# A change to a kernel

A Trainium2 kernel in raw Bass. Each change is traced through the code before it is run; then its result is given, and at the end why.

## The inputs

The reference program's inputs, by name, type and shape:

~~~text
x: float32 [8, 512, 256]
ctx_1024: float32 [8, 512, 256]
mask_Bx1xS2_bf1: bool [8, 1, 512]
L0_xattn_Wk: float32 [256, 256]
L0_xattn_bk: float32 [256]
L0_xattn_Wv: float32 [256, 256]
L0_xattn_bv: float32 [256]
L0_xattn_Wq: float32 [256, 256]
L0_xattn_bq: float32 [256]
L0_xattn_Wo: float32 [256, 256]
L0_xattn_bo: float32 [256]
L0_ffn_ln1_g: float32 [256]
L0_ffn_ln1_b: float32 [256]
L0_ffn_ln2_g: float32 [256]
L0_ffn_ln2_b: float32 [256]
L0_ffn_w_qkv: float32 [256, 768]
L0_ffn_w_o: float32 [256, 256]
L0_ffn_w_gate: float32 [256, 8]
L0_ffn_w1: float32 [8, 256, 1024]
L0_ffn_b1: float32 [8, 1024]
L0_ffn_w2: float32 [8, 1024, 256]
L0_ffn_b2: float32 [8, 256]
L1_xattn_Wq: float32 [256, 256]
L1_xattn_bq: float32 [256]
L1_xattn_Wk: float32 [256, 256]
L1_xattn_bk: float32 [256]
L1_xattn_Wv: float32 [256, 256]
L1_xattn_bv: float32 [256]
L1_ffn_w_gate: int32 [768, 256]
L1_ffn_w_up: int32 [768, 256]
L1_ffn_w_down: int32 [256, 768]
~~~

## The kernel

This version passes the check below. Parts that the changes do not touch are left out, as marked.

~~~python
import math
import numpy as np
import concourse.bass as bass
from concourse import mybir
from contextlib import ExitStack
F32 = mybir.dt.float32
BF16 = mybir.dt.bfloat16
I32 = mybir.dt.int32
U8 = mybir.dt.uint8
U32 = mybir.dt.uint32
F16 = mybir.dt.float16
ALU = mybir.AluOpType
# ... lines 13 to 15 left out
P = 128
B, S, D = 8, 512, 256
TT = S // P
# ... lines 19 to 21 left out
GH = 4
NG = H // GH
G_ALL = B * NG
EPS = 1e-5
NEG = -1e30
E_N, FF = 8, 1024
# ... lines 28 to 50 left out
class Ctx:
    def __init__(self, nc, tag, stack):
        self.nc, self.tag, self.stack, self.sems = nc, tag, stack, []
    def sb(self, name, shape, dt=F32):
        return self.stack.enter_context(self.nc.sbuf_tensor(f"{self.tag}_{name}", shape, dt))
    def ps(self, name, shape, dt=F32):
        return self.stack.enter_context(self.nc.psum_tensor(f"{self.tag}_{name}", shape, dt))
# ... lines 58 to 85 left out
NSC = 1024.0
PRODUCTS = ((0, 0), (0, 1), (1, 0))
LOW, HIGH = 1, 0
# ... lines 89 to 97 left out
def wide(pe, bank, w16, which, u, src):
    i = 0
    for wp, xp in PRODUCTS:
        for d in range(DC):
            last = pe.matmul(bank, w16[:, wp, d, which, u * P:(u + 1) * P], src[:, xp, d, :],
# ... lines 103 to 105 left out
def tall(pe, out, src, w16, which, t):
    i = 0
    for xp, wp in PRODUCTS:
        for d in range(DC):
            last = pe.matmul(out, src[:, xp, d, t * P:(t + 1) * P], w16[:, wp, d, which, :],
# ... lines 111 to 113 left out
def transposes(pe, psT, src, ident):
    for t in range(TT):
        for d in range(DC):
            last = pe.transpose(psT[:, d * S + t * P:d * S + (t + 1) * P], src[:, t, d * P:(d + 1) * P], ident)
    return last
KK, QQ, VV = 0, 1, 2
KROWS = 3 * HD
EROWS = KROWS + 3
RT = 64
SLOTS = 4
NHB = 2 * B
class Heads:
    def __init__(self, nc, stack, arena):
        self.k = [arena.take([P, GH, S], F16) for _ in range(SLOTS)]
        self.q = [arena.take([P, GH, S], F16) for _ in range(SLOTS)]
        self.ident, self.identh = arena.take([P, P]), arena.take([P, P], F16)
        self.idm, self.cmq, self.cmk = (arena.take([P, 3, P], F16) for _ in range(3))
        self.in_ = [stack.enter_context(nc.semaphore(f"heads_in{s}")) for s in range(SLOTS)]
    def load(self, sp, hb, e, qk, mask):
        s, b, blk, at = hb % SLOTS, hb // 2, hb % 2, e * RT
        src = qk[b].rearrange("k r (u d e h) s -> k r u e d (h s)", u=DC, e=2, h=GH)
        for kq, tile, first, mid, second in ((KK, self.k[s], LOW, HD, HIGH), (QQ, self.q[s], HIGH, 2 * HD, LOW)):
            for part, lo, hi in ((first, 0, mid), (second, mid, KROWS)):
                run = src[kq, part, blk, e]
                if hi - lo > HD:
                    run = run.unsqueeze(0).to_broadcast([2, HD, GH * S])
                sp.dma_start(tile[at + lo:at + hi].rearrange("p h n -> p (h n)"), run).then_inc(self.in_[s], 16)
        if mask is not None:
# ... lines 142 to 148 stand in the diff
    ctx = [c.sb(f"ctx{p}", [P, 2, DC, S], F16) for p in range(2)]
    yT = c.sb("yT", [P, 2, DC, S], F16)
    wf = c.sb("wf", [P, DC, 3, D])
    bk, bq, bv = c.sb("bk", [P, DC]), c.sb("bq", [P, DC]), c.sb("bv", [P, 2, D])
    stats = [c.sb(f"stats{p}", [P, TT, 6]) for p in range(2)]
    mv = [c.sb(f"mv{p}", [P, TT, 2]) for p in range(2)]
    va, norm, power = c.sb("va", [P, B, TT]), c.sb("norm", [P, B, 2, TT]), c.sb("power", [P, TT])
    ident = heads.ident
    m8, row = c.sb("m8", [B, S], U8), c.sb("row", [B, S], F16)
    psT = c.ps("psT", [P, DC * S])
    psK, psQ, psV = ([c.ps(f"{n}{k}", [P, S]) for k in range(2)] for n in ("psK", "psQ", "psV"))
    const_in, w_in, m_in, m_out = c.sem("const_in"), c.sem("w_in"), c.sem("m_in"), c.sem("m_out")
    x_in, c_in, qk_out = ([c.sem(f"{n}{p}") for p in range(2)] for n in ("x_in", "c_in", "qk_out"))
    (set_done, m_ready, wh_ready, wl_ready, bias_ready, ch_ready, ctx_ready, x_read, var_ready, va_ready, rstd_ready,
     nmr_ready, y_ready, t_ps, yh_ready, yT_ready, k_ps, kh_ready, kl_ready, q_ps, qh_ready, ql_ready, v_ps,
     v_free) = (
        c.sem(n) for n in ("set_done", "m_ready", "wh_ready", "wl_ready", "bias_ready", "ch_ready", "ctx_ready",
                           "x_read", "var_ready", "va_ready", "rstd_ready", "nmr_ready", "y_ready", "t_ps",
                           "yh_ready", "yT_ready", "k_ps", "kh_ready", "kl_ready", "q_ps", "qh_ready", "ql_ready",
                           "v_ps", "v_free"))
    QS, KS = WS16 * YS4, WS16
    CONSTS = 7 + SLOTS
    with nc.Block() as block:
        @block.sync
        def _(sp):
            def load(n):
                if n >= 2:
                    sp.wait_ge(y_ready, n - 1)
                sp.dma_start(xin[n % 2][:], scr["x_src"][n].rearrange("(t p) d -> p t d", p=P)
                             ).then_inc(x_in[n % 2], 16)
                if n >= 2:
                    sp.wait_ge(ctx_ready, n - 1)
                sp.dma_start(cin[n % 2][:], scr["c_src"][n].rearrange("(c p) s -> p c s", p=P)
                             ).then_inc(c_in[n % 2], 16)
            sp.dma_start(xin[0][:], scr["x_src"][0].rearrange("(t p) d -> p t d", p=P)).then_inc(x_in[0], 16)
            for k, name in enumerate(("wk", "wq", "wv")):
                sp.dma_start(wf[:, :, k, :], w[name]).then_inc(w_in, 16)
            sp.dma_start(cin[0][:], scr["c_src"][0].rearrange("(c p) s -> p c s", p=P)).then_inc(c_in[0], 16)
            load(1)
            for tile, src in ((bk[:], w["bk"]), (bq[:], w["bq"]), (bv[:, 0, :], w["bv"]), (bv[:, 1, :], w["bv"])):
                sp.dma_start(tile, src).then_inc(const_in, 16)
            sp.dma_start(m8[:], w["mask"]).then_inc(m_in, 16)
            sp.wait_ge(m_ready, 1)
            sp.dma_start(scr["mask"], row[:]).then_inc(m_out, 16)
            for n in range(B):
                if n + 2 < B:
                    load(n + 2)
                for k, ready in ((KK, kl_ready), (QQ, ql_ready)):
                    sp.wait_ge(ready, DC * (n + 1))
                    sp.dma_start(scr["qk"][n, k].rearrange("r (u p) s -> p r u s", p=P), pk[n % 2][:, k]
                                 ).then_inc(qk_out[n % 2], 16)
                if 2 <= n < 2 + 2 * FIRST_LOADS:
# ... lines 201 to 204 left out
                    heads.load(sp, hb, n % 2, scr["qk"], scr["mask"])
# ... lines 206 to 208 left out
        def _(pool):
# ... lines 210 to 217 left out
            identity(pool, heads.identh, set_done, 4)
            pool.memset(v_view(vall)[:, :, :, HD], 1.0).then_inc(set_done, 1)
            pool.memset(vall[:, B * TT * VROW:], 0.0).then_inc(set_done, 1)
            for s in range(SLOTS):
                pool.memset(heads.k[s][:], NSC).then_inc(set_done, 1)
            for n in range(B):
                if n + 1 < B:
                    pool.wait_ge(ch_ready, n + 2)
                    pool.tensor_tensor(ctx[(n + 1) % 2][:, LOW], cin[(n + 1) % 2][:], ctx[(n + 1) % 2][:, HIGH],
                                       ALU.subtract).then_inc(ctx_ready, 1)
                if n + 2 < B:
                    inverse(n + 2)
                if n < SLOTS:
                    pool.memset(heads.q[n][:], MC).then_inc(set_done, 1)
        @block.vector
        def _(dve):
# ... lines 234 to 250 left out
            for d in range(DC):
                dve.wait_ge(wh_ready, d + 1)
                dve.scalar_tensor_tensor(out=w16[:, LOW, d].rearrange("p k m -> p (k m)"),
                                         in0=wf[:, d].rearrange("p k m -> p (k m)"), scalar=WS16,
                                         in1=w16[:, HIGH, d].rearrange("p k m -> p (k m)"), op0=ALU.mult,
                                         op1=ALU.subtract).then_inc(wl_ready, 1)
            offset(0)
            dve.wait_ge(ch_ready, 1)
            dve.tensor_tensor(ctx[0][:, LOW], cin[0][:], ctx[0][:, HIGH], ALU.subtract).then_inc(ctx_ready, 1)
# ... lines 260 to 264 left out
            dve.tensor_scalar(row[:], m8[:], 1.0, MC, ALU.subtract, ALU.mult).then_inc(m_ready, 1)
            offset(1)
            dve.wait_ge(bias_ready, 2)
            for n in range(B):
                par = n % 2
                dve.wait_ge(yh_ready, n + 1)
                dve.scalar_tensor_tensor(out=yT[:, LOW].rearrange("p c s -> p (c s)"), in0=psT[:], scalar=YS4,
                                         in1=yT[:, HIGH].rearrange("p c s -> p (c s)"), op0=ALU.mult,
                                         op1=ALU.subtract).then_inc(yT_ready, 1)
                for u in range(DC):
                    dve.wait_ge(kh_ready, n * DC + u + 1)
                    dve.scalar_tensor_tensor(out=pk[par][:, KK, LOW, u, :], in0=psK[u][:], scalar=bk[:, u:u + 1],
                                             in1=pk[par][:, KK, HIGH, u, :], op0=ALU.add, op1=ALU.subtract
# ... lines 278 to 286 left out
                for u in range(DC):
                    dve.wait_ge(qh_ready, n * DC + u + 1)
                    dve.scalar_tensor_tensor(out=pk[par][:, QQ, LOW, u, :], in0=psQ[u][:], scalar=bq[:, u:u + 1],
                                             in1=pk[par][:, QQ, HIGH, u, :], op0=ALU.add, op1=ALU.subtract
# ... lines 291 to 294 left out
        def _(act):
            def context_high(n):
# ... lines 297 to 299 left out
                act.copy(ctx[n % 2][:, HIGH], cin[n % 2][:]).then_inc(ch_ready, 1)
# ... lines 301 to 309 left out
            for d in range(DC):
                act.mul(w16[:, HIGH, d], wf[:, d], WS16).then_inc(wh_ready, 1)
# ... lines 312 to 314 left out
            for n in range(B):
# ... lines 316 to 319 left out
                act.mul(yT[:, HIGH].rearrange("p c s -> p (c s)"), psT[:], YS4).then_inc(yh_ready, 1)
                if n >= 2:
                    act.wait_ge(qk_out[par], 32 * (n // 2))
                for u in range(DC):
                    act.wait_ge(k_ps, n * DC + u + 1)
                    act.activation(pk[par][:, KK, HIGH, u, :], psK[u][:], ACT.Identity, bias=bk[:, u:u + 1]
# ... lines 326 to 329 left out
                for u in range(DC):
                    act.wait_ge(q_ps, n * DC + u + 1)
                    act.activation(pk[par][:, QQ, HIGH, u, :], psQ[u][:], ACT.Identity, bias=bq[:, u:u + 1]
# ... lines 333 to 358 left out
def phase_second(nc, c, w, scr, vall, oall, xall, norm, heads, pk, w16):
# ... lines 360 to 369 left out
    ident = heads.ident
# ... lines 371 to 388 left out
    with nc.Block() as block:
        @block.sync
        def _(sp):
            def load(n):
                if n >= 2:
                    sp.wait_ge(xo_ready, 2 * (n - 1))
                sp.dma_start(xin[n % 2][:], scr["x_src"][n].rearrange("(t p) d -> p t d", p=P)
                             ).then_inc(x_in[n % 2], 16)
            sp.dma_start(wo[:], w["wo"]).then_inc(wo_in, 16)
            sp.dma_start(bo[:], w["bo"]).then_inc(const_in, 16)
            load(0)
            sp.dma_start(lng[:], w["lng"]).then_inc(const_in, 16)
            sp.dma_start(lnb[:], w["lnb"]).then_inc(const_in, 16)
            load(1)
            for k, name in enumerate(("wk", "wq", "wv")):
                sp.dma_start(wf[:, :, k, :], w[name]).then_inc(w_in, 16)
            load(2)
            load(3)
            for n in range(B):
                if n + 4 < B:
                    load(n + 4)
                for k, ready in ((KK, kl_ready), (QQ, ql_ready)):
                    sp.wait_ge(ready, DC * (n + 1))
                    sp.dma_start(scr["qk"][n, k].rearrange("r (u p) s -> p r u s", p=P), pk[n % 2][:, k]
                                 ).then_inc(qk_out[n % 2], 16)
                if 2 <= n < 2 + 2 * FIRST_LOADS:
# ... lines 415 to 417 left out
                    heads.load(sp, hb, n % 2, scr["qk"], None)
# ... lines 419 to 421 left out
        def _(pool):
# ... lines 423 to 438 left out
            for n in range(B):
# ... lines 440 to 443 left out
                if n < SLOTS:
                    pool.memset(heads.q[n][:], 0.0).then_inc(q_set, 1)
        @block.vector
        def _(dve):
# ... lines 448 to 479 left out
            for d in range(DC):
                dve.wait_ge(wh_ready, d + 1)
                dve.scalar_tensor_tensor(out=w16[:, LOW, d].rearrange("p k m -> p (k m)"),
                                         in0=wf[:, d].rearrange("p k m -> p (k m)"), scalar=lng[:, d:d + 1],
                                         in1=w16[:, HIGH, d].rearrange("p k m -> p (k m)"), op0=ALU.mult,
                                         op1=ALU.subtract).then_inc(wl_ready, 1)
# ... lines 486 to 495 left out
            for n in range(B):
                par = n % 2
                dve.wait_ge(yh_ready, n + 1)
                dve.scalar_tensor_tensor(out=yT[:, LOW].rearrange("p c s -> p (c s)"), in0=psT[:], scalar=YS4,
                                         in1=yT[:, HIGH].rearrange("p c s -> p (c s)"), op0=ALU.mult,
                                         op1=ALU.subtract).then_inc(yT_ready, 1)
# ... lines 502 to 504 left out
                def low(k, psX, bias, high, done):
                    for u in range(DC):
                        dve.wait_ge(high, n * DC + u + 1)
                        dve.scalar_tensor_tensor(out=pk[par][:, k, LOW, u, :], in0=psX[u][:], scalar=bias[:, u:u + 1],
                                                 in1=pk[par][:, k, HIGH, u, :], op0=ALU.add, op1=ALU.subtract
# ... lines 510 to 521 left out
        def _(act):
# ... lines 523 to 538 left out
            for d in range(DC):
                act.mul(w16[:, HIGH, d], wf[:, d], lng[:, d:d + 1]).then_inc(wh_ready, 1)
# ... lines 541 to 544 left out
            for n in range(B):
# ... lines 546 to 549 left out
                act.mul(yT[:, HIGH].rearrange("p c s -> p (c s)"), psT[:], YS4).then_inc(yh_ready, 1)
                if n >= 2:
                    act.wait_ge(qk_out[par], 32 * (n // 2))
                def high(k, psX, bias, made, done):
                    for u in range(DC):
                        act.wait_ge(made, n * DC + u + 1)
                        act.activation(pk[par][:, k, HIGH, u, :], psX[u][:], ACT.Identity, bias=bias[:, u:u + 1]
# ... lines 557 to 627 left out
                    turn(n + 3)
                project(QQ, psQ, q_ps, ql_ready)
def phase_attention(nc, c, causal, scr, vall, oall, heads, extra, spare, prep):
    LA = 2
    U = GH * TT
    NP_BUF, NE, NM_BUF = 24 if causal else 12, 3, 4
    K6, Q6, ident, identh, idm, cmq, cmk = (heads.k, heads.q, heads.ident, heads.identh, heads.idm, heads.cmq,
                                            heads.cmk)
    nm = [c.sb(f"nm{s}", [P, TT, 2, 2]) for s in range(NM_BUF)]
    nparts = [c.sb(f"nparts{s}", [P, TT * 2, 2, 2], F16) for s in range(2)]
    nrow = [c.sb(f"nrow{s}", [8, S], F16) for s in range(2)]
    prob = [c.sb(f"prob{k}", [P, 4, S]) if k else extra.take([P, 4, S]) for k in range(NP_BUF // 4)]
    oT = [c.sb(f"oT{s}", [P, S]) for s in range(2)]
    rc = [c.sb(f"rc{s}", [P, TT * GH]) for s in range(2)]
    psS = c.ps("psS", [P, 4, S])
    psSh = psS[:, :, :].bitcast(F16)
    psE = [c.ps(f"psE{k}", [P, S]) for k in range(NE)]
    psO = c.ps("psO", [P, S])
    SROWS = KROWS + (0 if causal else 1)
    ESC = 0.25 / (WS16 * YS4 * WS16 * (YS4 if causal else 1.0))
    qk, mask = scr["qk"], scr["mask"]
    N_LOAD, loaded_before = (LOADS1, 16 * LOADS0 * (NHB // SLOTS)) if causal else (LOADS0, 0)
    nrow_in = [c.sem(f"nrow_in{s}") for s in range(2)]
    (s_ps, s_free, e_ps, p_ready, pv_done, part_done, nparts_ready, nT_ps, nrow_ready, oT_ready, o_ps, rc_ready,
     on_ready) = (
        c.sem(n) for n in ("s_ps", "s_free", "e_ps", "p_ready", "pv_done", "part_done", "nparts_ready", "nT_ps",
                           "nrow_ready", "oT_ready", "o_ps", "rc_ready", "on_ready"))
# ... lines 655 to 666 stand in the diff
        return (G // 2) % SLOTS
    def pair_of(G, i):
        return (G % 2) * 2 + i
    def s_width(t):
        return (t + 1) * P if causal else S
    def e_width(t):
        return S - t * P if causal else S
    order = list(range(TT - 1, -1, -1)) if causal else list(range(TT))
    pairs = []
    for t in order:
        pairs += [(t, i) for i in range(2)] if 2 * s_width(t) > S else [(t, None)]
    NPAIR = len(pairs)
    EARLY = 4
    units = []
    for t in range(TT):
        units += [(t, (e, e + 2)) for e in range(2)] if 2 * e_width(t) <= S else [(t, (h,)) for h in range(GH)]
    NU = len(units)
    def unit_of(t, c4):
        return units.index(next(u for u in units if u[0] == t and c4 in u[1]))
    def misc(k):
        return ("misc", k, 0)
    WEIGH_AT = ({4: ((-1, 2), (-1, 3)), 10: ((0, 0),), 14: ((0, 1),)} if causal else
                {2: ((-1, 3),), 6: ((0, 0),), 10: ((0, 1),), 14: ((0, 2),)})
    uses = []
    for g in range(G_ALL + LA):
        if g < G_ALL:
            uses += [("pair", g, p) for p in range(EARLY)]
        if g >= 1:
            uses.append(misc(g - LA))
        if g < G_ALL:
            uses += [("pair", g, p) for p in range(EARLY, NPAIR)]
    uses.append(misc(G_ALL))
# ... lines 699 to 701 left out
    with nc.Block() as block:
        @block.gpsimd
        def _(pool):
            if causal:
                for G in range(G_ALL):
                    for t in range(TT):
                        own = [k for k, u in enumerate(units) if u[0] == t]
                        heads_in, w = len(units[own[0]][1]), e_width(t)
                        at = (G * NU + own[0]) % NP_BUF
                        diagonal = (prob[at // 4][:, at % 4:at % 4 + len(own), 0:heads_in * w]
                                    .rearrange("p k (h n) -> p k h n", h=heads_in)[:, :, :, 0:P])
                        pool.wait_ge(p_ready, G * NU + own[-1] + 1)
                        pool.affine_select(out=diagonal, in_=diagonal, compare_op=ALU.is_ge, fill=0.0, base=0,
                                           pattern=[[0, len(own)], [0, heads_in], [1, P]], channel_multiplier=-1
                                           ).then_inc(masked, 1)
                return
            pool.memset(idm[:], 0.0).then_inc(mask_set, 1)
            pool.memset(cmq[:], 0.0).then_inc(mask_set, 1)
            pool.memset(cmk[:], 0.0).then_inc(mask_set, 1)
            pool.wait_ge(mask_set, 3)
            for v in range(3):
                at = (v - 1) * RT
                pool.affine_select(out=idm[:, v, :], in_=idm[:, v, :], compare_op=ALU.not_equal, fill=MC, base=at,
                                   pattern=[[-1, P]], channel_multiplier=1)
                pool.affine_select(out=cmq[:, v, :], in_=cmq[:, v, :], compare_op=ALU.is_ge, fill=-MC, base=at,
                                   pattern=[[-1, P]], channel_multiplier=1)
# ... lines 728 to 734 stand in the diff
                    pool.tensor_copy(raw, raw.bitcast(I32)).then_inc(prep_own, 1)
                    steps += 1
                    pool.wait_ge(prep_own, steps)
                pool.tensor_scalar(raw, raw, scale, None, ALU.mult).then_inc(prep_own, 1)
                steps += 1
                pool.wait_ge(prep_own, steps)
                if i >= 2:
                    pool.wait_ge(pair_out[i % 2], 16 * (i // 2))
                pool.tensor_copy(pair[:, HIGH], raw).then_inc(prep_own, 1)
# ... lines 744 to 749 stand in the diff
                s, p0 = slot(G), (G % 2) * 2
                sp.wait_ge(nrow_ready, G + 1)
                for e in range(2):
                    at = e * RT + KROWS + 1
                    sp.dma_start(Q6[s][at:at + 2, p0:p0 + 2, :], nrow[G % 2][4 * e:4 * e + 4, :]
                                 ).then_inc(nrow_in[G % 2], 16)
            def raw_load(i):
                src, n, dst, scale, integer = prep[i]
                if i >= 2:
                    sp.wait_ge(pair_ready, i - 1)
                raw = raws[i % 2][:, 0:n].rearrange("p (c f) -> p c f", c=src.shape[1])
                sp.dma_start(raw.bitcast(I32) if integer else raw, src).then_inc(raw_in[i % 2], 16)
            def pair_store(i):
                src, n, dst, scale, integer = prep[i]
                sp.wait_ge(pair_ready, i + 1)
                sp.dma_start(dst, prepared[i % 2][:, :, 0:n]).then_inc(pair_out[i % 2], 16)
            shift_rows(0)
            if not causal:
                raw_load(0)
                raw_load(1)
            late = [(hb, e) for hb in range(FIRST_LOADS, SLOTS) for e in range(2)]
# ... lines 771 to 781 stand in the diff
                    heads.load(sp, G // 2 + SLOTS - 1, G % 2, qk, mask)
# ... lines 783 to 793 stand in the diff
        @block.tensor
        def _(pe):
            def banks_free(use):
                if place[use] < 2:
                    return
                kind, g, p = uses[place[use] - 2]
                if kind == "pair":
                    pe.wait_ge(s_free, g * NPAIR + p + 1)
                    return
                if g >= 1:
                    pe.wait_ge(on_ready, g)
                if g + 1 < G_ALL:
                    pe.wait_ge(nrow_ready, g + 2)
            def score(G, j):
                t, i, e = order[j // GH], j % GH // 2, j % 2
                p = next(k for k, (pt, pi) in enumerate(pairs) if pt == t and pi in (i, None))
                n, first = s_width(t), j % 2 == 0 and (i == 0 or pairs[p][1] is not None)
                use, s, pr, at = ("pair", G, p), slot(G), pair_of(G, i), e * RT
                if first:
                    banks_free(use)
                bank, col = banks(use) + e, i * n if pairs[p][1] is None else 0
                last = pe.matmul(psS[:, bank, col:col + n], Q6[s][at:at + SROWS, pr, t * P:(t + 1) * P],
                                 K6[s][at:at + SROWS, pr, 0:n], start=True, stop=not causal)
                if not causal:
                    last.then_inc(s_ps, 1)
                elif j % 2:
                    for u in range(2):
# ... lines 821 to 837 left out
            def weigh(G, t):
# ... lines 839 to 841 left out
                if causal:
# ... lines 843 to 851 left out
            def turn(k):
                use = misc(k)
                banks_free(use)
                if k + 1 < G_ALL:
                    G = k + 1
                    pe.wait_ge(nparts_ready, G + 1)
                    for t in range(TT):
                        last = pe.transpose(psSh[0:8, banks(use) + 1, t * P:(t + 1) * P],
                                            nparts[G % 2][:, 2 * t:2 * t + 2].rearrange("p x r i -> p (x r i)"),
                                            identh[:])
                    last.then_inc(nT_ps, 1)
# ... lines 863 to 869 left out
            def loaded(G):
                pe.wait_ge(heads.in_[slot(G)], loaded_before + 16 * N_LOAD * (G // 2 // SLOTS + 1))
            def score_number(k):
                G, j = divmod(k, U)
                if G >= G_ALL:
# ... lines 875 to 882 left out
            for G in range(G_ALL):
# ... lines 884 to 892 left out
            for g, t in WEIGH_AT[4 if causal else 2]:
                weigh(G_ALL - 1, t)
            turn(G_ALL)
        @block.scalar
        def _(act):
# ... lines 898 to 902 left out
            def shift_rows(G):
                act.wait_ge(nT_ps, G + 1)
# ... lines 905 to 908 left out
            for G in range(G_ALL):
                for k, (t, members) in enumerate(units):
                    unit, w = G * NU + k, len(members) * e_width(t)
                    if k == (8 if causal else 9) and G + 1 < G_ALL:
# ... lines 913 to 919 left out
                    if k == (5 if causal else 3) and G > 0:
                        evacuate(G - 1)
            evacuate(G_ALL - 1)
        @block.vector
        def _(dve):
            def top(G, p):
                t, i = pairs[p]
                at, n = banks(("pair", G, p)), s_width(t)
                if p == 0 and G >= NM_BUF:
                    dve.wait_ge(nparts_ready, G - NM_BUF + 1)
                dve.wait_ge(s_ps, G * U + order.index(t) * GH + (GH if i is None else 2 * i + 2))
                if i is None:
                    dve.tensor_reduce(nm[G % NM_BUF][:, t], psS[:, at:at + 2, 0:2 * n]
                                      .rearrange("p x (i n) -> p x i n", i=2), axis=AX.X, op=ALU.max,
                                      negate=True).then_inc(s_free, 1)
                else:
                    dve.tensor_reduce(nm[G % NM_BUF][:, t, :, i], psS[:, at:at + 2, 0:n], axis=AX.X, op=ALU.max,
                                      negate=True).then_inc(s_free, 1)
            def shift(G, k):
                src = nm[G % NM_BUF][:].rearrange("p t x i -> p (t x) i")
                dst = nparts[G % 2]
                if k == 0:
                    dve.wait_ge(s_free, (G + 1) * NPAIR)
                    if G >= 2:
                        dve.wait_ge(nT_ps, G - 1)
                    dve.tensor_scalar(dst[:, :, HIGH], src, 1.0 / NSC, None, ALU.mult).then_inc(part_done, 1)
                else:
                    dve.wait_ge(part_done, G + 1)
                    dve.scalar_tensor_tensor(out=dst[:, :, LOW], in0=src, scalar=1.0 / NSC, in1=dst[:, :, HIGH],
                                             op0=ALU.mult, op1=ALU.subtract).then_inc(nparts_ready, 1)
            def normalise(G):
                den = psS[:, banks(misc(G + 1)), :].rearrange("p (m c) -> p m c", c=HP)
                g = G % NG
                dve.wait_ge(o_ps, G + 1)
                dve.reciprocal(rc[G % 2][:], den[:, :, HD]).then_inc(rc_ready, 1)
                dve.wait_ge(rc_ready, G + 1)
                dve.tensor_tensor(oall[:, G // NG, :, g * GH * HD:(g + 1) * GH * HD]
                                  .rearrange("p t (c d) -> p t c d", c=GH),
                                  den[:, :, 0:HD].rearrange("p (t c) d -> p t c d", c=GH),
                                  rc[G % 2][:].rearrange("p (t c) -> p t c", c=GH).unsqueeze(3)
                                  .to_broadcast([P, TT, GH, HD]), ALU.mult).then_inc(on_ready, 1)
# ... lines 961 to 973 stand in the diff
            normalise(G_ALL - 1)
def phase_gates(nc, c, w, scr, oall, xall, norm1, ew_to, ew_in, slots, gsel, hist, ones, xs_out):
    y = [c.sb(f"y{p}", [P, TT, D]) for p in range(4)]
    xres, oT = ([c.sb(f"{n}{p}", [P, TT, D]) for p in range(2)] for n in ("xres", "oT"))
    yT = c.sb("yT", [P, DC, S])
    stats, mv = c.sb("stats", [P, TT, 6]), [c.sb(f"mv{p}", [P, TT, 2]) for p in range(2)]
    power, var, norm = c.sb("power", [P, TT]), c.sb("var", [P, B, TT]), c.sb("norm", [P, B, 2, TT])
    ident = c.sb("ident", [P, P])
    wo, wg, b2 = c.sb("wo", [P, DC, D]), c.sb("wg", [P, DC, E_N]), c.sb("b2", [E_N, D])
    lng, lnb = c.sb("lng", [P, DC]), c.sb("lnb", [P, DC])
    lg, ex = c.sb("lg", [P, TT, E_N]), c.sb("ex", [P, TT, E_N])
    lmax, tot = c.sb("lmax", [P, TT]), c.sb("tot", [P, TT])
    gt, eq = c.sb("gt", [P, TT, E_N, E_N]), c.sb("eq", [P, TT, E_N, E_N])
    lower = c.sb("lower", [P, E_N, E_N])
    gate = [c.sb(f"gate{p}", [P, TT, 2, E_N]) for p in range(2)]
    gT = c.sb("gT", [E_N, S])
    tri, sel, first = c.sb("tri", [P, P], BF16), c.sb("sel", [P, TT, E_N], BF16), c.sb("first", [P, E_N], BF16)
    part = c.sb("part", [P, E_N])
    which, hot, picked = (c.sb(n, [P, CHOSEN, TT, E_N]) for n in ("which", "hot", "picked"))
    slot_f = c.sb("slot_f", [P, CHOSEN, TT])
    psT, psG = c.ps("psT", [P, DC * S]), c.ps("psG", [P, S])
    psL = c.ps("psL", [P, 512])
    psV = [c.ps(f"psV{k}", [P, 2 * D]) for k in range(2)]
    psU = c.ps("psU", [P, DC * S])
    POS = 64
    const_in, set_done = c.sem("const_in"), c.sem("set_done")
    (u_ps, o_ready, y1_ready, v_ps, v_free, stats_done, agg_done, var_ready, rstd_ready, nmr_ready, z_ready,
# ... lines 1001 to 1017 left out
    with nc.Block() as block:
        @block.sync
        def _(sp):
            for tile, src in consts:
                sp.dma_start(tile[:], src).then_inc(const_in, 16)
            for e in (0, 1, 2, 3, 4):
                for k in range(2):
                    sp.dma_start(ew_to[:, e, k], scr["ew"][e, k]).then_inc(ew_in, 16)
            for e, turned in ((6, B // 2), (7, B)):
                sp.wait_ge(u_ps, turned)
                for k in range(2):
                    sp.dma_start(ew_to[:, e, k], scr["ew"][e, k]).then_inc(ew_in, 16)
        @block.gpsimd
        def _(pool):
# ... lines 1032 to 1058 left out
            def scatter(n, tiles):
# ... lines 1060 to 1062 left out
                for t in tiles:
                    for k in range(CHOSEN):
                        at = n * TT + t
                        pool.indirect_dma_start(scr["xs"], bass.IndirectOffsetOnAxis(slots[:, k, at:at + 1], 0),
# ... lines 1067 to 1077 left out
        def _(dve):
# ... lines 1079 to 1101 left out
            def ranks(n):
# ... lines 1103 to 1106 left out
                dve.tensor_tensor(ex[:], lg[:], lmax[:, :].unsqueeze(2).to_broadcast([P, TT, E_N]), ALU.subtract
# ... lines 1108 to 1120 left out
                link(dve.tensor_reduce(part[:], sel[:].rearrange("p t e -> p e t"), axis=AX.X, op=ALU.add))
                dve.tensor_tensor(hist[:, (n + 1) % 2], hist[:, n % 2], part[:], ALU.add).then_inc(hist_ready, 1)
# ... lines 1123 to 1286 left out
def phase_experts(nc, c, scr, ew_to, ew_in, slots, hist, ones, xs_out):
# ... lines 1288 to 1330 left out
    with nc.Block() as block:
        @block.sync
        def _(sp):
            sp.dma_start(lng[:], scr["g"]).then_inc(const_in, 16)
            sp.dma_start(lnb[:], scr["b"]).then_inc(const_in, 16)
            sp.wait_ge(set_done, N_SET)
            def zero_rows(at):
                sp.dma_start(scr["xs"][ds(at, TE)].rearrange("(p h) d -> p (h d)", h=2), zero
# ... lines 1339 to 1347 left out
            def load(s, q):
                e = sp.value_load(emap[0:1, ds(s, 1)], min_val=0, max_val=E_N - 1)
                at = sp.value_load(in_row[0:1, ds(s, 1)], min_val=0, max_val=E_N * REGION * TE)
                if not (isinstance(s, int) and s < 2):
                    sp.wait_ge(x_ps, s - 1)
                    sp.wait_ge(h_free, (s - 1) * FC + 8)
                sp.dma_start(b1[q][:], scr["b1"][ds(e, 1)].rearrange("o p f -> p (o f)")).then_inc(xt_in[q], 16)
                sp.dma_start(xt[q][:], scr["xs"][ds(at, TE)].rearrange("(h p) c -> p h c", p=P)
                             ).then_inc(xt_in[q], 16)
            def store(s, q):
                sp.wait_ge(y_free, s + 2)
                sp.dma_start(scr["ys"][ds(s * TE, TE)].rearrange("(h p) d -> p h d", p=P), yo[q][:]
                             ).then_inc(y_out[q], 16)
            def body(s, q):
                load(s, q)
# ... lines 1363 to 1384 left out
        def _(dve):
# ... lines 1386 to 1425 left out
            def x_low(s, q):
                dve.wait_ge(xh_ready, s + 1)
                dve.tensor_tensor(xT[q][:, LOW], xf[q][:], xT[q][:, HIGH], ALU.subtract).then_inc(x_ready, 1)
# ... lines 1429 to 1437 left out
            def body(s, q):
                if not (isinstance(s, int) and s < 2):
                    dve.wait_ge(y_ps, s - 1)
                for f in range(FP):
                    two = slice(2 * f, 2 * f + 2)
                    dve.wait_ge(h_free, s * FC + 2 * f + 2 + 8)
                    link(dve.tensor_copy(hl[q][:, 0, two, :], hf[:, two, :]))
                    dve.tensor_tensor(hl[q][:, 1, two, :], hf[:, two, :], hl[q][:, 0, two, :], ALU.subtract
# ... lines 1446 to 1455 left out
        def _(act):
            act.wait_ge(const_ready, 2)
            act.sem_inc(h_free, 8)
            def transposed(s, q):
# ... lines 1460 to 1468 left out
                act.copy(xT[q][:, HIGH], xf[q][:]).then_inc(xh_ready, 1)
# ... lines 1470 to 1481 left out
        def _(pe):
# ... lines 1483 to 1490 left out
                        last = pe.transpose(psX[q][:, ch * TE + h * P:ch * TE + (h + 1) * P],
                                            xt[q][:, h, ch * P:(ch + 1) * P], ident[:])
                last.then_inc(x_ps, 1)
            def hidden(s, q, e, f):
                pe.wait_ge(h_free, s * FC + 2 * f + 2)
                for j in range(2):
                    fc = 2 * f + j
                    n = 0
                    for wp, xp in PRODUCTS:
                        for d in range(DC):
                            at = d * FF + fc * P
                            last = pe.matmul(psH[f][:, j, :],
                                             ew_to[:, ds(e, 1), 0, wp, at:at + P].rearrange("p o f -> p (o f)"),
                                             xT[q][:, xp, d, :], start=n == 0, stop=n == len(PRODUCTS) * DC - 1)
                            n += 1
                last.then_inc(h_ps, 1)
            def output(s, q, e, f):
                pe.wait_ge(hl_ready, s * FP + f + 1)
                if f == 0:
                    pe.wait_ge(y_free, s + 1)
                for t in range(2):
                    for fc in (2 * f, 2 * f + 1):
                        for n, (wp, hp) in enumerate(PRODUCTS):
                            last = pe.matmul(psY[t][:, 0:D], hl[q][:, hp, fc, t * P:(t + 1) * P],
                                             ew_to[:, ds(e, 1), 1, wp, fc * D:(fc + 1) * D].rearrange("p o d -> p (o d)"),
                                             start=fc == 0 and n == 0, stop=fc == FC - 1 and n == len(PRODUCTS) - 1)
# ... lines 1517 to 1523 stand in the diff
            def body(s, q):
                pe.wait_ge(x_ready, s + 1)
                e = expert_of(s)
                if not (isinstance(s, int) and s == 0):
                    before = expert_of(s - 1)
                for f in range(FP):
                    hidden(s, q, e, f)
                    if f < 2:
                        if not (isinstance(s, int) and s == 0):
                            output(s - 1, 1 - q, before, f + 2)
                    else:
                        output(s, q, e, f - 2)
                    if f == 1 and not (isinstance(s, int) and s == TILES - 1):
                        transpose(s + 1, 1 - q)
            tiles(pe, body)
            e = expert_of(TILES - 1)
            for f in (2, 3):
                output(TILES - 1, 1 - TILES % 2, e, f)
def phase_last(nc, c, w, scr, xall, slots, gsel):
    WS = 16.0
    YS = 4.0
    QS, KS = WS * YS, WS
    IS = 2.0 ** -14
    HS = 2.0 ** -4
    PRODUCTS = ((0, 0), (0, 1), (1, 0))
    wgate, wup = (c.sb(n, [P, 2, DC, F2], F16) for n in ("wgate", "wup"))
# ... lines 1550 to 1626 left out
    with nc.Block() as block:
        @block.sync
        def _(sp):
            for dst, src in ((bq[:], w["bq"]), (bk[:], w["bk"]), (bv[:], w["bv"])):
                sp.dma_start(dst, src).then_inc(const_in, 16)
            def load_c(n, par):
                if not is_(n, 0, 1):
                    sp.wait_ge(ctx_ready, n - 1)
                sp.dma_start(cin[par][:], scr["ctxT"][ds(n, 1)].rearrange("o (c p) s -> p (o c) s", p=P)
# ... lines 1636 to 1642 left out
            for k, tile in ((1, wk), (2, wv), (0, wq)):
                sp.dma_start(tile[:].rearrange("p r c d -> p r (c d)"), scr["lw"][k]).then_inc(wqkv_in, 16)
# ... lines 1645 to 1647 left out
            for k, tile in enumerate((wgate, wup, wdown)):
                sp.dma_start(tile[:].rearrange("p r c d -> p r (c d)"), scr["lf"][k]).then_inc(wffn_in, 16)
            def body(n, par):
# ... lines 1651 to 1653 left out
                if not is_(n, 0):
                    sp.wait_ge(xo_ready, n)
                    sp.dma_start(scr["out"][ds(n - 1, 1)].rearrange("o (t p) d -> p (o t) d", p=P), xo[1 - par][:]
# ... lines 1657 to 1661 left out
        def _(pool):
# ... lines 1663 to 1670 left out
            def gather(n):
                if n >= 2:
                    pool.wait_ge(yg_used, n - 1)
                for t in range(TT):
                    for k in range(CHOSEN):
                        at = n * TT + t
                        pool.indirect_dma_start(yg[n % 2][:, t, k, :], None, scr["y"],
# ... lines 1678 to 1693 left out
        def _(dve):
# ... lines 1695 to 1700 left out
            def low(dst, src, scale, high):
                return dve.scalar_tensor_tensor(out=dst, in0=src, scalar=scale, in1=high, op0=ALU.mult,
                                                op1=ALU.subtract)
            def stats_of(src):
                for t in range(TT):
                    last = dve.bn_stats(stats[:, t, :], src[:, t, :])
# ... lines 1707 to 1710 left out
            def normed(k, src, dst):
                dve.wait_ge(rstd_ready, k + 1)
                for t in range(TT):
                    last = dve.tensor_scalar(dst[:, t, :], src[:, t, :], mv[:, t, 0:1], rstd[:, t:t + 1],
                                             ALU.subtract, ALU.mult)
# ... lines 1716 to 1733 left out
            def context_low(n, par):
                dve.wait_ge(ctxh_ready, n + 1)
                dve.tensor_tensor(ctx[par][:, 1], cin[par][:], ctx[par][:, 0], ALU.subtract).then_inc(ctx_ready, 1)
            def keys_low(n, par):
                for u in range(DC):
                    dve.wait_ge(kqh_ready, n * 4 + u + 1)
                    dve.scalar_tensor_tensor(out=kT[par][:, 1, u, :], in0=psG[u][:], scalar=bk[:, u:u + 1],
                                             in1=kT[par][:, 0, u, :], op0=ALU.add, op1=ALU.subtract
                                             ).then_inc(kq_ready, 1)
            def queries_low(n):
                for u in range(DC):
                    dve.wait_ge(kqh_ready, n * 4 + 2 + u + 1)
                    dve.scalar_tensor_tensor(out=qT[:, 1, u, :], in0=psG[u][:], scalar=bq[:, u:u + 1],
                                             in1=qT[:, 0, u, :], op0=ALU.add, op1=ALU.subtract
# ... lines 1748 to 1754 left out
            def values_low(n, par):
                dve.wait_ge(vh_ready, n + 1)
                dve.tensor_tensor(vv[par][:, 1], vf[:], vv[par][:, 0], ALU.subtract).then_inc(v_ready, 1)
# ... lines 1758 to 1762 left out
            def prob_low(n, t):
                dve.wait_ge(ph_ready, n * TT + t + 1)
                dve.tensor_tensor(pp[:, 1, t, :], pr[:, t, :], pp[:, 0, t, :], ALU.subtract).then_inc(pl_ready, 1)
# ... lines 1766 to 1772 left out
            def hidden_low(m, f):
                dve.wait_ge(hh_ready, m * F2C + f + 1)
                dve.tensor_tensor(hT[:, 1, f, :], hf[:, f % 2, :], hT[:, 0, f, :], ALU.subtract
# ... lines 1776 to 1862 left out
        def _(act):
# ... lines 1864 to 1914 left out
            def silu(m, f):
# ... lines 1916 to 1918 left out
                elif not is_(m, 0):
# ... lines 1920 to 1986 left out
        def _(pe):
            pe.wait_ge(set_done, 2)
            pe.wait_ge(wqkv_in, 48)
            def wide(bank, wt, u, src):
                i = 0
                for wp, xp in PRODUCTS:
                    for d in range(DC):
                        last = pe.matmul(bank[:], wt[:, wp, d, u * P:(u + 1) * P], src[:, xp, d, :],
# ... lines 1995 to 2034 left out
            def score(n, par, t):
                if t == 0:
# ... lines 2037 to 2039 left out
                    elif is_(n, 1):
# ... lines 2041 to 2058 left out
            def gate_up(m, f):
# ... lines 2060 to 2065 left out
                elif is_(m, B - 2):
# ... lines 2067 to 2116 left out
def build(nc, a, out):
    def scratch(name, shape, dt=F32):
        return nc.dram_tensor(f"s_{name}", shape, dt).ap()
    qk0, qk1 = (scratch(f"qk{k}", [B, 2, 2, D, S], F16) for k in range(2))
    mask = scratch("mask", [B, S], F16)
    xs = scratch("xs", [XROWS, D])
    ys = scratch("ys", [TILES * TE, D])
    ew = scratch("ew", [E_N, 2, P, 2, 2048], F16)
# ... lines 2125 to 2127 left out
    prep = []
    for e in range(E_N):
        prep += [(chunks(a["w1"][e]), 2048, ew[e, 0], WSCALE, False), (chunks(a["w2"][e]), 2048, ew[e, 1], WSCALE, False)]
    prep += [(chunks(a[n]), DC * D, lw[k], 16.0, False) for k, n in enumerate(("wq2", "wk2", "wv2"))]
    prep += [(chunks(a[n]), DC * F2, lf[k], 2.0 ** -14, True) for k, n in enumerate(("gate", "up", "down"))]
# ... lines 2133 to 2138 left out
    with ExitStack() as kept:
# ... lines 2140 to 2145 left out
        ew_in = kept.enter_context(nc.semaphore("ew_in"))
        xs_out = [kept.enter_context(nc.semaphore(f"xs_out{p}")) for p in range(4)]
        with ExitStack() as walled:
            wall = walled.enter_context(nc.sbuf_tensor("wall", [P, E_N * EW], F16))
# ... lines 2150 to 2152 left out
            ew_to = wall[:].rearrange("p (e k r n) -> p e k r n", e=E_N, k=2, r=2)
            arena = Arena(wall)
            vall = arena.take([P, B * TT * VROW + HP])
            heads = Heads(nc, kept, arena)
            w16 = Arena(wall, arena.at).take([P, 2, DC, 3, D], F16)
            assert arena.at + 4096 <= 5 * EW
            spare = xall[:].rearrange("p b t d -> p (b t d)").bitcast(F16)
            phase("t0", phase_first,
                  {"wk": chunks(a["wk0"]), "wq": chunks(a["wq0"]), "wv": chunks(a["wv0"]), "bk": a["bk0"], "bq": a["bq0"],
                   "bv": a["bv0"].partition_broadcast(P), "mask": a["mask"]},
                  {"x_src": a["x"], "c_src": a["ctxT"], "qk": qk0, "mask": mask}, vall, heads, pk, w16)
            phase("a0", phase_attention, False, {"qk": qk0, "mask": mask}, vall, oall, heads, Arena(wall, arena.at), spare, prep)
            phase("t1", phase_second,
                  {"wk": chunks(a["wk1"]), "wq": chunks(a["wq1"]), "wv": chunks(a["wv1"]), "wo": chunks(a["wo0"]),
                   "bo": a["bo0"].partition_broadcast(P), "lng": a["g1"], "lnb": a["be1"]},
                  {"x_src": a["x"], "qk": qk1}, vall, oall, xall, norm1, heads, pk, w16)
            phase("a1", phase_attention, True, {"qk": qk1, "mask": None, "ew": ew, "ew_to": ew_to, "ew_in": ew_in},
                  vall, oall, heads, Arena(wall, arena.at), None, None)
            phase("t2", phase_gates,
                  {"wo": chunks(a["wo1"]), "lng": a["g2"], "lnb": a["be2"], "wg": chunks(a["wg"]), "b2": a["b2"]},
                  {"xs": xs, "ew": ew}, oall, xall, norm1, ew_to, ew_in, slots, gsel, hist, ones, xs_out)
            phase("ex", phase_experts, {"b1": a["b1"], "g": a["g2"], "b": a["be2"], "xs": xs, "ys": ys},
                  ew_to, ew_in, slots, hist, ones, xs_out)
# ... lines 2176 to 2178 left out
def kernel(**inputs):
# ... lines 2180 to 2187 left out
    arrays = {
        "x": t["x"], "ctxT": t["ctx_1024"].transpose(0, 2, 1),
        "mask": t["mask_Bx1xS2_bf1"].reshape(B, S).view(np.uint8),
# ... lines 2191 to 2211 left out
~~~

## The check

Each version is built for the chip and then run in the instruction-level simulator with its race detector on. The run must end, and the outputs must be finite and agree with the reference within bounds. A version can fail by a data race, a semaphore race, a deadlock, NaN or inf, wrong values, a read of memory that it has not written, or a refusal by the build. The simulator fills memory that was never written with NaN and refuses most reads of bytes that still belong to an earlier tile.

## Change 1, to the kernel above

~~~diff
--- before.py
+++ after.py
@@ -142,7 +142,7 @@
             sp.dma_start(self.k[s][at + KROWS:at + KROWS + 1, :, :],
                          mask[b:b + 1, :].unsqueeze(1).to_broadcast([1, GH, S])).then_inc(self.in_[s], 16)
 LOADS0, LOADS1 = 10, 8
-FIRST_LOADS = 2
+FIRST_LOADS = 3
 def phase_first(nc, c, w, scr, vall, heads, pk, w16):
     xin, y = ([c.sb(f"{n}{p}", [P, TT, D]) for p in range(2)] for n in ("xin", "y"))
     cin = [c.sb(f"cin{p}", [P, DC, S]) for p in range(2)]
@@ -655,12 +655,13 @@
     if causal:
         masked = c.sem("masked")
     else:
+        nscaled = c.sb("nscaled", [P, TT * 2, 2])
         mask_set, pair_ready, prep_own = c.sem("mask_set"), c.sem("pair_ready"), c.sem("prep_own")
         raw_in, pair_out = ([c.sem(f"{n}{p}") for p in range(2)] for n in ("raw_in", "pair_out"))
         buffers = Arena(spare)
         raws = [buffers.take([P, 2048]) for _ in range(2)]
         prepared = [buffers.take([P, 2, 2048], F16) for _ in range(2)]
-        assert len(prep) < G_ALL - 1
+        assert len(prep) < G_ALL - 3
     def prob_of(unit):
         return prob[unit % NP_BUF // 4][:, unit % 4]
     def slot(G):
@@ -728,7 +729,23 @@
                 pool.affine_select(out=cmk[:, v, :], in_=cmk[:, v, :], compare_op=ALU.is_ge, fill=-MC, base=-at,
                                    pattern=[[1, P]], channel_multiplier=-1)
             steps = 0
+            def shift_parts(G):
+                nonlocal steps
+                src = nm[G % NM_BUF][:].rearrange("p t x i -> p (t x) i")
+                dst = nparts[G % 2]
+                pool.wait_ge(s_free, (G + 1) * NPAIR)
+                pool.tensor_scalar(nscaled[:], src, 1.0 / NSC, None, ALU.mult).then_inc(prep_own, 1)
+                steps += 1
+                pool.wait_ge(prep_own, steps)
+                if G >= 2:
+                    pool.wait_ge(nT_ps, G - 1)
+                pool.tensor_copy(dst[:, :, HIGH], nscaled[:]).then_inc(prep_own, 1)
+                steps += 1
+                pool.wait_ge(prep_own, steps)
+                pool.tensor_tensor(dst[:, :, LOW], nscaled[:], dst[:, :, HIGH], ALU.subtract).then_inc(nparts_ready, 1)
+            shift_parts(0)
             for i, (src, n, dst, scale, integer) in enumerate(prep):
+                shift_parts(i + 1)
                 raw, pair = raws[i % 2][:, 0:n], prepared[i % 2][:, :, 0:n]
                 pool.wait_ge(raw_in[i % 2], 16 * (i // 2 + 1))
                 if integer:
@@ -744,6 +761,8 @@
                 steps += 1
                 pool.wait_ge(prep_own, steps)
                 pool.tensor_tensor(pair[:, LOW], raw, pair[:, HIGH], ALU.subtract).then_inc(pair_ready, 1)
+            for G in range(len(prep) + 1, G_ALL):
+                shift_parts(G)
         @block.sync
         def _(sp):
             def shift_rows(G):
@@ -771,11 +790,8 @@
             for G in range(G_ALL):
                 if G + 1 < G_ALL:
                     shift_rows(G + 1)
-                if G == 0:
-                    heads.load(sp, *late[0], qk, mask)
-                    heads.load(sp, *late[1], qk, mask)
-                elif G <= 2:
-                    heads.load(sp, *late[G + 1], qk, mask)
+                if G < len(late):
+                    heads.load(sp, *late[G], qk, mask)
                 if G >= 2 and G // 2 + SLOTS - 1 < NHB:
                     if G % 2 == 0:
                         sp.wait_ge(p_ready, G * NU)
@@ -783,11 +799,12 @@
                 if not causal:
                     if 2 <= G < len(prep) + 2:
                         pair_store(G - 2)
-                    if 2 <= G < len(prep):
-                        raw_load(G)
-                elif G in (4, 6):
-                    k = (G - 4) // 2
-                    sp.dma_start(scr["ew_to"][:, 5, k], scr["ew"][5, k]).then_inc(scr["ew_in"], 16)
+                    if 2 <= G + 1 < len(prep):
+                        raw_load(G + 1)
+                elif 4 <= G < 12:
+                    k, half, part = (G - 4) // 4, (G - 4) // 2 % 2, slice((G - 4) % 2 * 1024, (G - 4) % 2 * 1024 + 1024)
+                    sp.dma_start(scr["ew_to"][:, 5, k, half, part], scr["ew"][5, k, :, half, part]
+                                 ).then_inc(scr["ew_in"], 16)
             if not causal:
                 for p in range(2):
                     sp.wait_ge(pair_out[p], 16 * ((len(prep) + 1 - p) // 2))
@@ -961,13 +978,13 @@
             for G in range(LA):
                 for p in range(NPAIR):
                     top(G, p)
-                    if G == 1 and p < 2:
+                    if causal and G == 1 and p < 2:
                         shift(0, p)
             for G in range(G_ALL):
                 for p in range(NPAIR):
                     if G + LA < G_ALL:
                         top(G + LA, p)
-                    if p < 2 and G + 1 < G_ALL:
+                    if causal and p < 2 and G + 1 < G_ALL:
                         shift(G + 1, p)
                     if p == EARLY - 1 and G > 0:
                         normalise(G - 1)
@@ -1517,7 +1534,7 @@
                 if f == FP - 1:
                     last.then_inc(y_ps, 1)
             pe.wait_ge(map_ready, 2)
-            pe.wait_ge(ew_in, 16 * 2 * E_N)
+            pe.wait_ge(ew_in, 16 * (2 * (E_N - 1) + 8))
             transpose(0, 0)
             def expert_of(s):
                 return pe.value_load(emap[0:1, ds(s, 1)], min_val=0, max_val=E_N - 1)
~~~

### Trace

1. The hunks, in order.
 - (a) `FIRST_LOADS` 2 to 3: one more head block (slot 2) is loaded by both projection phases.
 - (b) Non-causal attention gains `nscaled` [P, 8, 2] fp32, and the assert becomes `len(prep) < G_ALL - 3`.
 - (c) Pool gains `shift_parts`, which reads `nm` and writes `nscaled` and `nparts`. It waits on `s_free`, `nT_ps` and `prep_own`, and increments `prep_own` and `nparts_ready`.
 - (d) Pool gains a tail loop of `shift_parts`.
 - (e) Sync issues the `late` loads one per G.
 - (f) `raw_load(G + 1)` replaces `raw_load(G)`, and the expert-5 weights arrive in 8 pieces.
 - (g) Vector runs `shift` only when causal.
 - (h) The PE wait on `ew_in` is changed.

2. Sizes. `KROWS = 3 * HD`, and `KROWS + 3` rows fit `RT = 64`. The lines fixing HD are left out; HD = 16 with D = 256 gives H = 16, NG = 4, G_ALL = 32. `prep` has 16 + 3 + 3 = 22 entries, and 22 < 28 holds. Non-causal NPAIR is 4 * 2 = 8. `nscaled` adds 64 bytes per partition, a small growth.

3. Hunk (a), first phase. The condition now admits n = 2..7. The formula for `hb` and its waits are left out; the load takes `n % 2` as e, which fits two trips per hb, so n = 6, 7 would be hb 2, b = 1. Is `scr["qk"][1]` complete by then? ACT waits `qk_out[1] >= 32` before writing `pk` for n = 3, and both stores of n = 1 make that 32. Sync has waited `kl_ready` and `ql_ready` of n = 3 before n = 6, so those stores have landed whatever the hidden wait says. Semaphore completeness at 32 is sound because the n = 3 stores cannot be issued before ACT passes.

4. Slot 2 memory. `heads.k[2]` is set before Pool's loop and `heads.q[2]` at Pool's n = 2. Sync loads at n = 6. The exact `set_done` wait is hidden. Pool has meanwhile incremented `ctx_ready` several times after the memset, and Sync's `load(7)` at n = 5 waits for `ctx_ready >= 6`. The printed lines show no omission. The second phase has the same shape with `q_set`, and its hidden wait stays a small open risk. `pk[1]` ordering there uses the same `qk_out` wait.

5. Hunk (e). `late` is now [(3,0), (3,1)], issued at G = 0 and G = 1. Slot 2 still receives the same number of increments on `heads.in_[2]`, only earlier, and that semaphore lives in `kept`. PE's `loaded` total therefore stays right.

6. Hunk (c), operands. `nm` rearranges to [P, 8, 2], equal to `nscaled` and to `dst[:, :, HIGH]`. All are SBUF, so the Trainium skill's PSUM ban on GPSIMD is not touched. The fp32 to fp16 copy and the mixed subtraction match forms used for `pair`. Values: high = fp16(nm/1024), low = nm/1024 - high, the same as before.

7. Pool read-after-write. The scaling increments `prep_own` and Pool waits `steps`; the HIGH copy does likewise before the subtraction. `steps` is declared `nonlocal`, and the prep body keeps adding one per increment: after shift 0 it is 2, after shift 1 it is 4, and prep 0 (two or three counted steps) continues from there. Every increment is counted, so no wait is ambiguous.

8. Does the next scaling overwrite `nscaled` before the last subtraction has read it? Between shift 0 and shift 1 there is no direct wait on `nparts_ready`. Shift 1 waits `s_free >= 16`. In `uses`, group 1 has pairs 0..3, misc(-1), pairs 4..7. Pair 5 is two places after misc(-1), so `banks_free` waits `nrow_ready >= 1`, which follows the transposes, which follow `nparts_ready >= 1`. In general `s_free >= (G+1)*8` implies `nparts_ready >= G`. The reuse is ordered by that chain.

9. `nm` reuse. `top(G, 0)` for G >= 4 waits `nparts_ready >= G - 3`, meaning shift G-4 finished, the previous user of that slot. The shift's reader waited on `s_free`, which counts all reductions of the group. `nparts` reuse: `nT_ps >= G - 1` means group G-2 has been transposed before the HIGH write.

10. Could Pool and Sync lock? Pool runs shift 0, shift 1, prep 0, shift 2, prep 1, and so on. Sync at G needs `nrow_ready >= G + 2`, thus shift G+1, which follows prep G-1. That prep needs raw G-1, issued at Sync trip G-2, and `pair_out` of store G-3, issued at trip G-1. Both precede trip G.
 - First: raw 0 and raw 1 come before the loop; trip 1 issues raw 2 after `pair_ready >= 1`.
 - Middle, G = 10: store 8 waits `pair_ready >= 9`, raw 11 waits 10; prep 9 precedes shift 11, already passed.
 - Last: raw 21 at G = 20, store 21 at G = 23; the tail runs shifts 23..31.
 With the old `raw_load(G)` timing, prep G-1 would have waited on raw G-1 from trip G-1, so the advance only loosens it.

11. The wider cycle. Sync trip G even waits `p_ready >= G * NU`. Exponentials of groups up to G-1 need shift G at most, which follows prep G-2 and its store at trip G-2. PE's `turn(G)` needs shift G+1, after prep G-1, needing only Sync trip G-1. No requirement points forward. Vector's `top(G+2, 0)` needs shift G-2, also behind.

12. Raw buffers. Raw i waits `pair_ready >= i - 1`, so prep i-2 has finished reading, and two loads never share one `raw_in` semaphore in flight. The Trainium skill warns of shared DMA semaphores in flight; prep i-2 waited for its own 16 first, so the warning does not bite.

13. Hunk (f), weights. G = 4..11 gives k = 0,0,0,0,1,1,1,1, half = 0,0,1,1,0,0,1,1, part alternating 0:1024 and 1024:2048. Source `ew[5, k, :, half, part]` and destination are both [P, 1024], covering all bytes. Destination slot 5 starts beyond `arena.at + 4096`, the extent of `extra`. Sources were stored in a0, whose Sync tail waits `pair_out` for both parities.

14. Hunk (h). The gates phase adds 2 * 5 + 2 * 2 = 14 increments, and hunk (f) adds 8, for 22 * 16 = 352. The wait is 16 * (14 + 8) = 352. It matches.

15. Hunk (g). Non-causal Vector loses its `s_free`, `part_done` and `nT_ps` waits; Pool carries the first and last, and nobody else waits `part_done` in the printed lines. Causal is unchanged.

16. Weighing. The riskiest new access is the unguarded rewrite of `nscaled`, closed by `pe.wait_ge(nrow_ready, g + 2)` in `banks_free` feeding `s_free`. The residual doubt is the hidden waits around the slot 2 loads. The forecast is a pass.

Verdict before the run: it passes the check (chance of passing: 84 in 100).

### Result

The version passed the check. It also gave the right result on a Trainium2 chip.

## Why change 1 passed

A near version deadlocked:

~~~text
DeadlockException: Deadlock detected!
simulate(): machine quiescent with 47 timeline(s) still parked — deadlock:
  core 0 I-1258: parked on SemWait { wait: SyncWait { sync_type: semaphore, id: 161, ant_name: Some("a0_raw_in0"), wait_mode: sem_ge_imm, wait_value: Some(32), wait_reg: None }, receive_overhead_ns: 35 }
  core 0 I-1632: parked on SemWait { wait: SyncWait { sync_type: semaphore, id: 153, ant_name: Some("a0_nrow_ready"), wait_mode: sem_ge_imm, wait_value: Some(5), wait_reg: None }, receive_overhead_ns: 0 }
[cut]
~~~

From that version to this one:

~~~diff
--- before.py
+++ after.py
@@ -798,8 +798,8 @@
                     heads.load(sp, G // 2 + SLOTS - 1, G % 2, qk, mask)
                 if not causal:
-                    if 3 <= G < len(prep) + 3:
-                        pair_store(G - 3)
-                    if 2 <= G - 1 < len(prep):
-                        raw_load(G - 1)
+                    if 2 <= G < len(prep) + 2:
+                        pair_store(G - 2)
+                    if 2 <= G + 1 < len(prep):
+                        raw_load(G + 1)
                 elif 4 <= G < 12:
                     k, half, part = (G - 4) // 4, (G - 4) // 2 % 2, slice((G - 4) % 2 * 1024, (G - 4) % 2 * 1024 + 1024)
~~~

The easiest place to break is the ring between Pool and Sync. Pool now runs `shift_parts(i + 1)` and then prep `i`, so shift G+1 comes after prep G-1. Sync trip G begins with `shift_rows(G + 1)`, which waits `nrow_ready >= G + 2` and so needs shift G+1. Raw G-1 must therefore be issued on trip G-1 or earlier. The line `raw_load(G + 1)` issues it on trip G-2, and its own wait, `pair_ready >= G`, needs only prep G-1.

The near version had `raw_load(G - 1)`, guarded by `2 <= G - 1`, so raw 2 was issued on trip 3. Trip 3 first waits for `nrow_ready` 5, which needs shift 4. Pool runs shift 4 after prep 2, and prep 2 waits for `raw_in0` at 32, the increment of raw 2. The message shows both parked waits, `a0_raw_in0` at 32 and `a0_nrow_ready` at 5.

The stores are also in time: prep G-1 needs store G-3, and `pair_store(G - 2)` issues it on trip G-1. The rule comes from the code and the message: nothing a Pool step waits for may be issued by Sync behind a wait on that step's result.

The trace in hindsight. The forecast was right, and step 10 decided it. It places raw G-1 on trip G-2 and store G-3 on trip G-1, both before trip G; the recount agrees.

Step 2 miscounts one bound: with G_ALL = 32 the assert compares 22 with `G_ALL - 3`, which is 29 and not 28. It holds either way.

Step 11 is false in one phrase, "prep G-2 and its store at trip G-2". `pair_store(G - 2)` runs on trip G. The store issued on trip G-2 is store G-4, the one that prep G-2 waits for. The conclusion stands.

Step 16 ranks the `nscaled` rewrite first. Step 8 closes that soundly, but the near version broke in the ring of step 10.

Steps 3 and 4 left hidden waits around the slot 2 loads open; the pass settles them for the simulator, and the chip run gave the right result.

To carry over. When work that feeds a chain is moved onto a queue that also runs a load-dependent pipeline, write down the trip on which each load and store is issued and the wait at the head of that trip. Check that the result awaited there does not follow a step needing that load or store.
